# A change to a kernel

A Trainium2 kernel in Tile. Each change is traced through the code before it is run; then its result is given, and at the end why.

## The inputs

From the reference program:

~~~python
kernel_name = 'mk_prb_d2_jaxref_r4_7aa8d6'
~~~

The reference program's inputs, by name, type and shape:

~~~text
L0_attn_x: float32 [2, 2048, 256]
L0_attn_w_qkv: float32 [256, 768]
L0_attn_w_out: float32 [256, 256]
L0_ffn_w1: float32 [1024, 256]
L0_ffn_b1: float32 [1024]
L0_ffn_w2: float32 [256, 1024]
L0_ffn_b2: float32 [256]
L1_attn_time_mix_k: float32 [256]
L1_attn_time_mix_v: float32 [256]
L1_attn_time_mix_r: float32 [256]
L1_attn_W_k: float32 [256, 256]
L1_attn_W_v: float32 [256, 256]
L1_attn_W_r: float32 [256, 256]
L1_attn_W_o: float32 [256, 256]
L1_attn_time_decay: float32 [256]
L1_attn_time_first: float32 [256]
L1_ffn_router: float32 [256, 8]
L1_ffn_experts_gate: float32 [8, 256, 128]
L1_ffn_experts_up: float32 [8, 256, 128]
L1_ffn_experts_down: float32 [8, 128, 256]
L1_ffn_shared_gate: float32 [256, 256]
L1_ffn_shared_up: float32 [256, 256]
L1_ffn_shared_down: float32 [256, 256]
~~~

## The kernel

This version passes the check below. Parts that the changes do not touch are left out, as marked.

~~~python
from collections import deque
from contextlib import ExitStack, nullcontext
import numpy as np
import concourse.bass as bass
import concourse.tile as tile
from concourse import bass_isa, mybir
from concourse._compat import with_exitstack
from concourse.masks import make_identity
F32 = mybir.dt.float32
F32R = mybir.dt.float32r
F16 = mybir.dt.float16
I32 = mybir.dt.int32
# ... lines 13 to 15 left out
AX = mybir.AxisListType
PSUM = bass.MemoryType.PSUM
DRAM = bass.MemoryType.DRAM
B, T, C = 2, 2048, 256
NH, HD = 16, 16
HID = 1024
NE = 8
ED = 128
P = 128
CH = 512
NT = CH // P
NCHUNK = B * T // CH
CT = 256
N2 = CT // P
CPB = T // CH
VW = NH * 17 + 15
# ... lines 32 to 42 stand in the diff
SPQ = mybir.EngineType.SP
INPUTS = [
    "L0_attn_x", "L0_attn_w_qkv", "L0_attn_w_out", "L0_ffn_w1", "L0_ffn_b1", "L0_ffn_w2", "L0_ffn_b2",
# ... lines 46 to 50 left out
class Layer:
    def __init__(self, tc, io, out, ctx):
        self.tc, self.nc, self.io, self.out, self.ctx = tc, tc.nc, io, out, ctx
        self.V, self.S, self.G, self.PE = tc.nc.vector, tc.nc.scalar, tc.nc.gpsimd, tc.nc.tensor
        pool = lambda n, b, **k: ctx.enter_context(tc.tile_pool(name=n, bufs=b, **k))
# ... lines 56 to 66 stand in the diff
    def setup(self):
        V, G, c, dr = self.V, self.G, self.const, self.dr
        self.id32 = c("id32", [P, P])
        make_identity(self.nc, self.id32)
        self.mhalf = c("mhalf", [P, NT])
        G.memset(self.mhalf, -0.5)
        self.iota = c("iota", [P, NE])
        G.iota(self.iota, pattern=[[1, NE]], base=0, channel_multiplier=0, allow_small_or_imprecise_dtypes=True)
        self.iot = c("iot", [P, 40])
        G.iota(self.iot, pattern=[[1, 40]], base=0, channel_multiplier=0, allow_small_or_imprecise_dtypes=True)
# ... lines 77 to 81 left out
        self.xd = [dr.tile([CH, 2 * C], F16, name=f"xd{k}") for k in range(NCHUNK)]
        self.rd = [dr.tile([CH, C], F32, name=f"rd{k}") for k in range(NCHUNK)]
        self.x1d = [dr.tile([CH, C], F32, name=f"x1d{k}") for k in range(NCHUNK)]
        self.x2d = [dr.tile([CH, C], F32, name=f"x2d{k}") for k in range(NCHUNK)]
        self.cap = [CH * (b - a) for a, b in GROUPS]
        self.ntl = [-(-((2 * n + NE * (P - 1)) // P) // 2) * 2 for n in self.cap]
# ... lines 88 to 93 left out
        V = self.V
# ... lines 95 to 100 left out
        V = self.V
# ... lines 102 to 115 left out
    def split(self, hi, lo, src, s, eng=None):
        if eng is self.S:
            self.S.activation(hi, src, AF.Copy, scale=s)
        elif eng is self.G:
            self.G.tensor_scalar(hi, src, s, 1.0, ALU.mult, ALU.mult)
        else:
            self.V.tensor_scalar(hi, src, s, None, ALU.mult)
        self.V.scalar_tensor_tensor(lo, src, s, hi, ALU.mult, ALU.subtract)
    def weights_a(self, st, p0):
        nc, V, S, G, PE, io, c = self.nc, self.V, self.S, self.G, self.PE, self.io, self.const
# ... lines 126 to 143 left out
        for cc in range(2):
# ... lines 145 to 149 left out
        V.tensor_reduce(self.al1, w1, AX.X, ALU.add, apply_absolute_value=True)
        V.tensor_scalar(self.al1, self.al1, 1.0 / C, None, ALU.mult)
        al2 = c("al2", [P, 2])
        V.tensor_reduce(al2, w2, AX.X, ALU.add, apply_absolute_value=True)
# ... lines 154 to 166 left out
        self.sh = self.mulc(2.0**14, rh)
# ... lines 168 to 172 left out
        self.e0, self.r0 = self.pow2(self.amr[:, 2:3])
# ... lines 174 to 179 left out
    def weights_b(self, st):
        nc, V, S, G, PE, io, c = self.nc, self.V, self.S, self.G, self.PE, self.io, self.const
        wo = st.tile([P, 2, C], F32, name="wo")
# ... lines 183 to 196 left out
        gu = st.tile([P, NE + 2, 2, 2 * ED], F32, name="gu")
# ... lines 198 to 222 left out
        e1, r1 = self.pow2(m(3))
        self.wo = c("wo", [P, 2, 2, C], F16)
        self.split(self.wo[:, 0], self.wo[:, 1], wo, self.mulc(2.0**11, r1), S)
        self.so = self.mulc(2.0**6, self.r0)
        self.ou = self.mulc(2.0**-17, self.e0, e1)
# ... lines 228 to 237 left out
        self.gts = self.mulc(2.0**-12, e3)
        e4, r4 = self.pow2(m(8))
        ws4 = self.mulc(2.0**11, r4)
        self.fu = self.mulc(2.0**-8, e3, e3, e4)
# ... lines 242 to 259 left out
        self.gu = c("guw", [P, NE + 2, 2, 2, 2 * ED], F16)
# ... lines 261 to 265 left out
    def layernorm(self, x, xn, name):
        V, G, wk = self.V, self.G, self.sm
# ... lines 268 to 281 left out
    def mm3(self, out, lh, ll, rh, rl, start, stop, **k):
        n = len(lh)
        seq = [(lh[i], rh[i]) for i in range(n)] + [(ll[i], rh[i]) for i in range(n)] + [(lh[i], rl[i]) for i in range(n)]
        for i, (a, b) in enumerate(seq):
            self.PE.matmul(out, a, b, start=start and i == 0, stop=stop and i == len(seq) - 1, **k)
    def prepare(self, c, xp):
        nc, V, G = self.nc, self.V, self.G
        x = xp.tile([P, NT, C], F32, tag="x", name=f"x{c}", bufs=3)
        nc.sync.dma_start(x, self.io["L0_attn_x"].flatten_outer_dims()[c * CH : (c + 1) * CH].rearrange("(t p) d -> p t d", p=P))
        xn = xp.tile([P, NT, C], F32, tag="xn", name=f"xn{c}", bufs=1)
        self.layernorm(x, xn, f"a{c}")
        xhl = xp.tile([P, NT, 2 * C], F16, tag="xhl", name=f"xhl{c}")
        self.halves(xhl, xn)
        xT = xp.tile([P, 4, CH], F16, tag="xT", name=f"xT{c}")
# ... lines 296 to 301 left out
    def ffn_in(self, c, u, xp):
        S, PE = self.S, self.PE
        _, xT, h = self.s0[c]
        if u % 2 == 0:
            self.psh = self.psS.tile([P, 2, CH], F32, tag="s", name=f"psh{c}_{u}")
        ps = self.psh[:, u % 2]
        for k in range(4):
            PE.matmul(ps, self.s1T[:, k % 2, u * P : (u + 1) * P], xT[:, k], start=k == 0, stop=k == 3)
        hf = xp.tile([P, CH], F32, tag="hf", name=f"hf{c}_{u}", bufs=3)
        S.activation(hf, ps, AF.Gelu, bias=self.b1[:, u : u + 1], scale=self.al1[:, u : u + 1])
        self.split(h[:, u, 0], h[:, u, 1], hf, self.sh, self.G)
    def ffn_out(self, c, t, xp):
        V, G, PE = self.V, self.G, self.PE
        x, _, h = self.s0[c]
        ps = self.mtile(f"psr{c}_{t}")[:, 0:C]
        for u in range(8):
            for hl in range(2):
                PE.matmul(ps, h[:, u, hl, t * P : (t + 1) * P], self.s2T[:, u], start=u == 0 and hl == 0, stop=u == 7 and hl == 1)
# ... lines 320 to 322 left out
        self.nc.sync.dma_start(self.rd[c][t * P : (t + 1) * P], r)
    def stageA(self, c):
        nc, V, S, G, PE, wk = self.nc, self.V, self.S, self.G, self.PE, self.wk
        i = c % CPB
        ex = self.exact
# ... lines 328 to 340 stand in the diff
                load(t + 1)
            xT = xTs[t]
            kT = self.kv.tile([P, 4 * npk, P], SD, tag="kT", name=f"kT{nm}")
# ... lines 344 to 347 left out
            lh = [xT[:, cc] for cc in range(2)]
            ll = [xT[:, 2 + cc] for cc in range(2)]
            w = lambda hl, a, b: [self.wq[:, hl, cc, a:b] for cc in range(2)]
# ... lines 351 to 377 stand in the diff
                dup = lambda x: x.unsqueeze(2).to_broadcast([P, NH, 2, 16])
                V.tensor_copy(ks[:, :, 0:64].rearrange("p h (r e) -> p h r e", r=2)[:, :, :, 0:16], dup(rk))
# ... lines 380 to 386 stand in the diff
                    V.tensor_tensor(kr, kr, self.krun, ALU.max)
                self.krun = kr
                bd = self.sm.tile([P, NH], F32, tag="bd", name=f"bd{nm}")
                V.tensor_tensor(bd, n2[:, 0:NH], kr, ALU.add)
                V.tensor_tensor(self.bmax, self.bmax, bd, ALU.max)
# ... lines 392 to 398 stand in the diff
    def exact_rows(self, c, t, rq, rk, qT, kT, kTs):
        V, S, PE, wk = self.V, self.S, self.PE, self.wk
        nm = f"{c}_{t}"
        st = self.qk.bitcast(F32)
        qs, ks = st[:, 0], st[:, 1]
        V.tensor_scalar(qs[:, :, 0:16], rq, 0.25, None, ALU.mult)
        V.memset(qs[:, :, 16:17], 0.0)
        V.tensor_copy(ks[:, :, 0:16], rk)
        def turn(src, dsts, w):
            ps = self.mtile(f"psx{nm}_{w}")
            for g in range(4):
                PE.transpose(ps[:, g * P : (g + 1) * P], src[:, 4 * g : 4 * g + 4, :].rearrange("p a b -> p (a b)"), self.id32)
            for g, dst in enumerate(dsts):
                V.tensor_copy(dst, ps[:, g * P : (g + 1) * P])
        q = [x[:, 0, t * P : (t + 1) * P] for x in qT]
        turn(qs, q, 0)
        turn(ks, [kT[:, g] for g in range(4)], 1)
        tiles = [x for cc in range(c - c % CPB, c) for x in self.kTs[cc]] + kTs + [kT]
        m = self.sm.tile([P, NH, CPB + 1], F32, tag="xm", name=f"xm{nm}")
        V.memset(m, NEG)
        for h in range(NH):
            g, r = h // 4, slice(32 * (h % 4), 32 * (h % 4) + 32)
            past = tiles[:-1]
            for n in range(0, len(past), 4):
                ps = self.mtile(f"psm{nm}_{h}_{n}")
                k = min(4, len(past) - n)
                for j in range(k):
                    PE.matmul(ps[:, j * P : (j + 1) * P], q[g][r], past[n + j][r, g, :], start=True, stop=True)
# ... lines 427 to 433 stand in the diff
        V.tensor_scalar(qs[:, :, 16:17], qs[:, :, 16:17], -1.0, None, ALU.mult)
        turn(qs, q, 2)
    def slot(self, b, nh):
        return b if nh == 2 else b % 2 * 2 + b // 2
    def scores(self, blk, g, j, a):
        V, S, G, PE, wk = self.V, self.S, self.G, self.PE, self.wk
        c, t0, nq = blk
        c0, f0 = c - c % CPB, (c % CPB) * NT + t0
        kT = self.kTs[c0 + j // NT][j % NT]
        q0, qw, nh = max(0, j - f0) * P, nq * P, 2 * NT // nq
        s = self.psS.tile([P, nh, qw], F32, tag="s", name=f"s{c}_{t0}_{g}_{j}_{a}")
        for b in range(nh):
            h = nh * a + b
            r, n, m = (slice(32 * h, 32 * h + 32), g, 0) if self.exact else (slice(64 * (h % 2), 64 * (h % 2) + 64), 2 * g + h // 2, h // 2)
            PE.matmul(s[:, self.slot(b, nh), q0:], kT[r, n, :], self.qTs[c][g][r, m, t0 * P + q0 : t0 * P + qw], start=True, stop=True)
        if self.exact and j >= f0:
            sd = s[:, :, q0 : q0 + P]
            V.tensor_tensor(sd, sd, self.maskT.unsqueeze(1).to_broadcast([P, nh, P]), ALU.add)
        p = wk.tile([P, nh, qw], F32, tag="p", name=f"p{c}_{t0}_{g}_{j}_{a}", bufs=3)
        S.activation(p[:, :, q0:], s[:, :, q0:], AF.Exp)
        if j >= f0:
            pd = p[:, :, q0 : q0 + P]
            V.tensor_tensor(pd, pd, self.causal.unsqueeze(1).to_broadcast([P, nh, P]), ALU.mult)
        return p
    def weigh(self, blk, g, j, a, p):
        V, PE, wk = self.V, self.PE, self.wk
        c, t0, nq = blk
        c0, f0 = c - c % CPB, (c % CPB) * NT + t0
        nk, q0, qw, nh = f0 + nq, max(0, j - f0) * P, nq * P, 2 * NT // nq
        v = self.vs[c0 + j // NT][j % NT]
        if j == 0 and a == 0:
            self.pv = self.psPV.tile([P, CH], F32, tag="pv", name=f"pv{c}_{t0}_{g}")
            if g == 0:
                self.o = wk.tile([P, nq, C], F32, tag="o", name=f"o{c}_{t0}", bufs=1)
        pv, o = self.pv, self.o
        for b in range(nh):
# ... lines 470 to 479 stand in the diff
        p4 = ps[:, 0:qw].rearrange("p (t h e) -> p t h e", t=nq, e=32)
        rc = self.sm.tile([P, nq, 4], F32, tag="rc", name=f"rc{c}_{t0}_{g}")
        V.tensor_scalar(rc, p4[:, :, :, 16], 1e-30, None, ALU.max)
        V.reciprocal(rc, rc)
        for t in range(nq):
            V.tensor_tensor(
# ... lines 486 to 515 stand in the diff
        nm = f"{c}_{hf}"
        grp = next((k for k, (a, b) in enumerate(GROUPS) if a <= c < b), None)
        n0 = 0 if grp is None else (c - GROUPS[grp][0]) * NT + hf * N2
        t2 = lambda tag, shape=(P, 2, CT), dt=F32, bufs=1: wk.tile(list(shape), dt, tag=tag, name=f"{tag}{nm}", bufs=bufs)
        small = lambda n, sh, dt=F32: self.sm.tile(sh, dt, tag=n, name=f"{n}{nm}")
        rows = slice(hf * CT, (hf + 1) * CT)
        if (c, hf) in self.x1:
            x1 = self.x1[c, hf]
        else:
            x1 = t2("x1", (P, N2, C))
            nc.sync.dma_start(x1, self.x1d[c][rows].rearrange("(t p) d -> p t d", p=P))
        if n0 == 0:
            V.memset(self.cnt, 0.0)
# ... lines 529 to 550 stand in the diff
                PE.matmul(psr[:, t * NE : (t + 1) * NE], x32[:, cc, 1 + t * P : 1 + (t + 1) * P], self.rt[:, cc], start=cc == 0, stop=cc == 1)
        lg = psr[:, 0 : N2 * NE].rearrange("p (t e) -> p t e", e=NE)
        mx, pb, sm = small("rmx", [P, N2]), small("rpb", [P, N2, NE]), small("rsm", [P, N2])
        V.tensor_reduce(mx, lg, AX.X, ALU.max)
        bc = lambda x, n=NE: x.unsqueeze(2).to_broadcast([P, N2, n])
        V.tensor_tensor(pb, lg, bc(mx), ALU.subtract)
        S.activation(pb, pb, AF.Exp)
# ... lines 558 to 564 stand in the diff
            V.max_index(i8[:, t], m8[:, t], pb[:, t])
        tl = slice(n0, n0 + N2)
# ... lines 567 to 569 left out
        V.tensor_copy(cf, m8[:, :, 0:2])
        oh = small("roh", [P, N2 * 2, NE])
        ef = ei.rearrange("p t k -> p (t k)").unsqueeze(2).to_broadcast([P, N2 * 2, NE])
        V.tensor_tensor(oh, self.iota.unsqueeze(1).to_broadcast([P, N2 * 2, NE]), ef, ALU.is_equal)
# ... lines 574 to 633 stand in the diff
            V.scalar_tensor_tensor(d2[:, eh], po[:, eh], w_ap, kS[:, eh], ALU.add, ALU.subtract)
# ... lines 635 to 647 stand in the diff
        S.activation(d1, d1, AF.Exp, scale=-1.0)
# ... lines 649 to 692 stand in the diff
        p4 = ps.rearrange("p (t k n) -> p t k n", t=2, k=2)
# ... lines 694 to 700 stand in the diff
            V.tensor_tensor(th, th, p4[:, :, 1], ALU.mult)
        else:
            for t in range(2):
                V.scalar_tensor_tensor(th[:, t], th[:, t], coef[t], p4[:, t, 1], ALU.mult, ALU.mult)
        return th
# ... lines 706 to 709 left out
        return x.rearrange("p e a b c -> p (e a) b c") if len(x.shape) == 5 else x.rearrange("p e a b -> p (e a) b")
    def expert_turn(self, nm, th):
# ... lines 712 to 718 stand in the diff
        ps = self.mtile(f"psy{nm}")
        for t in range(2):
            tok = slice(t * P, (t + 1) * P)
            w = lambda hl: [self.expert(self.dn, ids[t])[:, hl]]
            self.mm3(ps[:, t * C : (t + 1) * C], [hT[:, 0, tok]], [hT[:, 1, tok]], w(0), w(1), True, True)
        return ps
    def dispatch(self, grp, nm, n0, oa, o4, xhl):
        V, G, PE = self.V, self.G, self.PE
        cap, SR = self.cap[grp], self.cap[grp] + P
        tl = slice(n0, n0 + N2)
        ei, rk = self.ei[:, tl], self.rk[:, tl]
        small = lambda n, sh, dt=F32: self.sm.tile(sh, dt, tag=n, name=f"{n}{nm}")
        ps = self.mtile(f"psrk{nm}")
        for m, mat in enumerate((self.below, self.ones)):
            PE.matmul(ps[:, m * N2 * NE : (m + 1) * N2 * NE], mat, oa.rearrange("p t e -> p (t e)"), start=True, stop=True)
        rr = small("rrr", [P, N2, NE])
        for t in range(N2):
            V.tensor_tensor(rr[:, t], ps[:, t * NE : (t + 1) * NE], self.cnt, ALU.add)
            V.tensor_tensor(self.cnt, self.cnt, ps[:, (N2 + t) * NE : (N2 + t + 1) * NE], ALU.add)
        for t in range(N2):
            V.tensor_tensor(o4[:, t], o4[:, t], rr[:, t].unsqueeze(1).to_broadcast([P, 2, NE]), ALU.mult)
        V.tensor_reduce(rk.rearrange("p t k -> p (t k)"), o4.rearrange("p t k e -> p (t k) e"), AX.X, ALU.add)
        V.tensor_scalar(rk, rk, float(cap - 1), None, ALU.min)
        po = small("rpo", [P, N2 * 2], I32)
        V.scalar_tensor_tensor(po, ei.rearrange("p t k -> p (t k)"), float(SR), rk.rearrange("p t k -> p (t k)"), ALU.mult, ALU.add)
        for t in range(N2):
            for k in range(2):
                G.indirect_dma_start(self.xsd[grp], bass.IndirectOffsetOnAxis(ap=po[:, 2 * t + k : 2 * t + k + 1], axis=0), xhl[:, t], None)
    def stageE(self, grp):
        nc, V, S, G, PE, wk = self.nc, self.V, self.S, self.G, self.PE, self.wk
        cap, SR, ntl = self.cap[grp], self.cap[grp] + P, self.ntl[grp]
        nt = cap // P
        one = lambda n, sh, dt=F32: self.cp.tile(sh, dt, tag=n, name=f"{n}{grp}{self.exact}")
# ... lines 752 to 757 left out
        V.tensor_tensor_scan(ic, self.ones1.to_broadcast([P, NE]), te, 0.0, ALU.mult, ALU.add)
        V.tensor_tensor(ex, ic, te, ALU.subtract)
        it = self.iot[:, 0:ntl].unsqueeze(2).to_broadcast([P, ntl, NE])
        b8 = lambda x: x.unsqueeze(1).to_broadcast([P, ntl, NE])
        ge, lt = (wk.tile([P, 40, NE], F32, tag="ys", name=f"{k}{grp}", bufs=2)[:, 0:ntl] for k in ("ege", "elt"))
# ... lines 763 to 769 stand in the diff
        V.tensor_reduce(ff[:, 0:ntl], lt, AX.X, ALU.add)
        V.tensor_copy(fi[:, 0:ntl], ff[:, 0:ntl])
        V.tensor_tensor(lt, it, b8(ex), ALU.subtract)
        V.tensor_scalar(te, self.iota, float(SR), None, ALU.mult)
        V.scalar_tensor_tensor(lt.rearrange("p a b -> p (a b)"), lt.rearrange("p a b -> p (a b)"), float(P), ge.rearrange("p a b -> p (a b)"), ALU.mult, ALU.mult)
        V.tensor_tensor(ge, ge, b8(te), ALU.mult)
        V.tensor_tensor(lt, lt, ge, ALU.add)
# ... lines 777 to 783 stand in the diff
        V.tensor_scalar(ex, ex, float(P), None, ALU.mult)
        pi = one(f"epi{grp}", [P, nt * 2], I32)
        ei = self.ei[:, 0:nt].rearrange("p t k -> p (t k)")
        for k in range(0, nt * 2, 8):
            V.tensor_tensor(lt[:, 0:8], b8(self.iota)[:, 0:8], ei[:, k : k + 8].unsqueeze(2).to_broadcast([P, 8, NE]), ALU.is_equal)
            V.tensor_tensor(lt[:, 0:8], lt[:, 0:8], b8(ex)[:, 0:8], ALU.mult)
            V.tensor_reduce(of[:, k : k + 8], lt[:, 0:8], AX.X, ALU.add)
# ... lines 791 to 797 stand in the diff
                n = min(8, ntl - i)
                _, self.off = nc.values_load_multi_w_load_instructions(oi[0:1, i : i + n], engines=[SPQ], min_val=0, max_val=NE * SR - P)
            xs[i] = wk.tile([P, 4, P], F16, tag="xe", name=f"xe{grp}_{i}", bufs=4)
# ... lines 801 to 809 stand in the diff
                    _, self.eid = nc.values_load_multi_w_load_instructions(fi[0:1, i : i + n], engines=[PEQ], min_val=0, max_val=NE - 1)
# ... lines 811 to 829 stand in the diff
            nc.sync.dma_start(x2, self.x2d[c][r : r + P])
            ys = []
            for k in range(2):
# ... lines 833 to 843 stand in the diff
        self.s0 = {}
        with tc.tile_pool(name="p0", bufs=1) as p0, tc.tile_pool(name="xp", bufs=2) as xp:
            with tc.tile_pool(name="wsta", bufs=1) as st:
                self.weights_a(st, p0)
                self.prepare(0, xp)
            with tc.tile_pool(name="wstb", bufs=1) as st:
                wb = self.weights_b(st)
                self.prepare(1, xp)
                z = st.tile([P, 2 * C], F16, name="z")
                V.memset(z, 0.0)
                self.zero = self.dr.tile([P, 2 * C], F16, name="zero")
                nc.sync.dma_start(self.zero, z)
                for c in range(NCHUNK):
                    for u in range(8):
# ... lines 858 to 860 left out
                        if u == 4 and c + 2 < NCHUNK:
# ... lines 862 to 875 left out
        G.affine_select(self.below, self.ones, pattern=[[1, P]], compare_op=ALU.is_ge, fill=0.0, base=-1, channel_multiplier=-1)
        self.causal = c("causal", [P, P])
        V.memset(self.causal, 1.0)
        G.affine_select(self.causal, self.causal, pattern=[[1, P]], compare_op=ALU.is_ge, fill=0.0, base=0, channel_multiplier=-1)
# ... lines 880 to 886 left out
        self.wk = self.ctx.enter_context(tc.tile_pool(name="work", bufs=1))
# ... lines 888 to 898 left out
        with tc.If(tight < 1):
            self.mask = c("mask", [P, P])
            V.memset(self.mask, 0.0)
            G.affine_select(self.mask, self.mask, pattern=[[-1, P]], compare_op=ALU.is_ge, fill=-1e30, base=0, channel_multiplier=1)
            self.maskT = c("maskT", [P, P])
            V.memset(self.maskT, 0.0)
            G.affine_select(self.maskT, self.maskT, pattern=[[1, P]], compare_op=ALU.is_ge, fill=-1e30, base=0, channel_multiplier=-1)
# ... lines 906 to 909 left out
    def ordered(self):
        e = mybir.EngineType
        names = {"p": e.PE, "a": e.Activation, "v": e.DVE, "g": e.Pool, "s": e.SP}
        return self.tc.manual_schedule(engines={names[x] for x in MANUAL}) if MANUAL else nullcontext()
# ... lines 914 to 980 stand in the diff
def rope_tables():
    inv = (np.float32(1.0) / np.float32(10000.0) ** (np.arange(0, HD, 2, dtype=np.float32) / np.float32(HD))).astype(np.float32)
# ... lines 983 to 990 left out
def kernel(**inputs):
# ... lines 992 to 996 left out
    io = {n: nc.dram_tensor(f"in_{n}", a.shape, mybir.dt.from_np(a.dtype), kind="ExternalInput").ap() for n, a in arrays.items()}
# ... lines 998 to 1002 left out
~~~

## The check

Each version is built for the chip and then run in the instruction-level simulator with its race detector on. The run must end, and the outputs must be finite and agree with the reference within bounds. A version can fail by a data race, a semaphore race, a deadlock, NaN or inf, wrong values, a read of memory that it has not written, or a refusal by the build. The simulator fills memory that was never written with NaN and refuses most reads of bytes that still belong to an earlier tile. Tile gives a tile its slot at its first write; tiles of one tag take their slots in the order in which the code first writes them, while other ready work may be reordered; a deadlock over slots is found when the kernel is built.

## Change 1, to the kernel above

~~~diff
--- before.py
+++ after.py
@@ -32,11 +32,21 @@
 EPS = 1e-5
 NEG = -3.0e38
 BOUND = 31.0
-LAG = 2
-PACE = 2000.0
-MINSTEP = 250
+LAG = 3
+PACE = 620.0
+MINSTEP = 60
 YB = 2
-MANUAL = ""
+MANUAL = "p"
+UNIT = 900.0
+HOLD = 3500.0
+LX = 1.0
+AE = 8
+AB = 4
+OTE = "v"
+HP = 1000
+HM = 0
+PVB = 1
+PMB = 3
 GROUPS = [(0, 4), (4, 7)]
 BLOCKS = [(c, 0, NT) for c in range(NCHUNK - 1)] + [(NCHUNK - 1, 0, N2), (NCHUNK - 1, N2, N2)]
 PEQ = mybir.EngineType.PE
@@ -56,11 +66,13 @@
         self.cp = pool("const", 1)
         self.sm = pool("small", 2)
         self.psS = pool("psS", 2, space=PSUM)
-        self.psPV = pool("psPV", 1, space=PSUM)
-        self.psM = pool("psM", 3, space=PSUM)
+        self.psPV = pool("psPV", PVB, space=PSUM)
+        self.psM = pool("psM", PMB, space=PSUM)
         self.dr = pool("dr", 1, space=DRAM)
+        self.slots, self.clock = [0.0] * PMB, 0.0
     def mtile(self, name, dt=F32):
         n = CH if dt == F32 else 2 * CH
+        self.slots[self.slots.index(min(self.slots))] = self.clock + HOLD
         return self.psM.tile([P, n], dt, tag="m", name=name)
     def const(self, name, shape, dt=F32):
         return self.cp.tile(shape, dt, tag=name, name=name)
@@ -328,13 +340,13 @@
         SD = F32 if ex else F16
         npk = 1 if ex else 2
         kTs, vs = [], []
-        qT = [wk.tile([P, npk, CH], SD, tag="qT", name=f"qT{c}_{g}", bufs=6) for g in range(4)]
+        qT = [wk.tile([P, npk, CH], SD, tag="qT", name=f"qT{c}_{g}", bufs=8) for g in range(4)]
         xTs = {}
         def load(t):
             xTs[t] = wk.tile([P, 4, P], F16, tag="xTa", name=f"xTa{c}_{t}", bufs=2)
             nc.sync.dma_start_transpose(xTs[t], self.xd[c][t * P : (t + 1) * P])
         load(0)
-        yield 0
+        yield 0, 0
         for t in range(NT):
             nm = f"{c}_{t}"
             if t + 1 < NT:
@@ -351,27 +363,27 @@
             pv = self.mtile(f"psv{nm}")
             self.mm3(pv[:, 0:C], lh, ll, w(0, 2 * C, 3 * C), w(1, 2 * C, 3 * C), True, True)
             S.activation(vh[:, :, 0:16], pv[:, 0:C].rearrange("p (h e) -> p h e", e=16), AF.Copy, scale=self.wqu)
-            yield 650
+            yield 650, 0
             ps = self.mtile(f"psqk{nm}")
             self.mm3(ps, lh, ll, w(0, 0, 2 * C), w(1, 0, 2 * C), True, True)
-            ra = wk.tile([P, CH], F32, tag="ra", name=f"ra{nm}", bufs=1)
+            ra = wk.tile([P, CH], F32, tag="ra", name=f"ra{nm}", bufs=2)
             rb = wk.tile([P, CH], F32, tag="rb", name=f"rb{nm}", bufs=1)
             pos = i * NT + t
             tab = lambda k: self.cs[:, k, pos, :].rearrange("p (e t) -> p e t", t=2).unsqueeze(1).to_broadcast([P, 2 * NH, 8, 2])
             r4 = lambda x: x.rearrange("p (h e t) -> p h e t", e=8, t=2)
             V.tensor_tensor(r4(ra), r4(ps), tab(0), ALU.mult)
             V.tensor_tensor(r4(rb), r4(ps)[:, :, :, ::-1], tab(1), ALU.mult)
-            rot = wk.tile([P, CH], F32, tag="rot", name=f"rot{nm}", bufs=2)
+            rot = ra
             G.tensor_tensor(rot, ra, rb, ALU.add)
-            yield 1300
+            yield 1300, 0
             rq = rot[:, 0:C].rearrange("p (h e) -> p h e", e=16)
             rk = rot[:, C:].rearrange("p (h e) -> p h e", e=16)
             if ex:
                 self.exact_rows(c, t, rq, rk, qT, kT, kTs)
             else:
-                S.activation(ra, rot, AF.Square)
+                S.activation(rb, rot, AF.Square)
                 n2 = self.sm.tile([P, 2 * NH], F32, tag="n2", name=f"n2{nm}")
-                V.tensor_reduce(n2, ra.rearrange("p (h e) -> p h e", e=16), AX.X, ALU.add)
+                V.tensor_reduce(n2, rb.rearrange("p (h e) -> p h e", e=16), AX.X, ALU.add)
                 kr = self.sm.tile([P, NH], F32, tag="kr", name=f"kr{nm}")
                 G.partition_all_reduce(kr, n2[:, NH:], P, bass_isa.ReduceOp.max)
                 qs, ks = self.qk[:, 0], self.qk[:, 1]
@@ -380,7 +392,7 @@
                 V.tensor_tensor(ks[:, :, 16:32], rk, ks[:, :, 0:16], ALU.subtract)
                 flat = lambda x: x.rearrange("p h e -> p (h e)")
                 nc.sync.dma_start_transpose(kT, flat(ks))
-                yield 0
+                yield 0, 0
                 V.tensor_scalar(qs[:, :, 0:32].rearrange("p h (r e) -> p h r e", r=2), dup(rq), 0.25, None, ALU.mult)
                 V.scalar_tensor_tensor(qs[:, :, 32:48], rq, 0.25, qs[:, :, 0:16], ALU.mult, ALU.subtract)
                 if pos > 0:
@@ -392,7 +404,7 @@
                 V.tensor_scalar(qs[:, :, 48:49], bd.unsqueeze(2), -0.125, None, ALU.mult)
                 for g in range(4):
                     nc.sync.dma_start_transpose(qT[g][:, :, t * P : (t + 1) * P], flat(qs)[:, g * 256 : (g + 1) * 256])
-            yield 0
+            yield 0, 0
             kTs.append(kT)
             vs.append(v)
         self.kTs[c], self.vs[c], self.qTs[c] = kTs, vs, qT
@@ -427,7 +439,7 @@
                 V.tensor_reduce(m[:, h, n // 4 : n // 4 + 1], ps[:, 0 : k * P], AX.X, ALU.max)
             ps = self.mtile(f"psd{nm}_{h}")
             PE.matmul(ps[:, 0:P], q[g][r], kT[r, g, :], start=True, stop=True)
-            ra = wk.tile([P, P], F32, tag="ra", name=f"xd{nm}_{h}", bufs=1)
+            ra = wk.tile([P, P], F32, tag="rb", name=f"xd{nm}_{h}", bufs=1)
             V.tensor_tensor(ra, ps[:, 0:P], self.mask, ALU.add)
             V.tensor_reduce(m[:, h, CPB : CPB + 1], ra, AX.X, ALU.max)
         V.tensor_reduce(qs[:, :, 16:17], m, AX.X, ALU.max)
@@ -470,10 +482,13 @@
             k = nh * a + b
             h, r = 4 * g + k, 32 * k
             PE.matmul(pv[r : r + 32, q0:qw], v[:, 17 * h : 17 * h + 32], p[:, self.slot(b, nh), q0:], start=j == 0, stop=j == nk - 1, skip_group_check=True)
-        if j < nk - 1 or nh * (a + 1) < 4:
-            return
+    def finish(self, blk, g, pv, o):
+        V, PE, wk = self.V, self.PE, self.wk
+        c, t0, nq = blk
+        qw = nq * P
         oT = wk.tile([P, CH], F32, tag="oT", name=f"oT{c}_{t0}_{g}", bufs=1)
         V.tensor_copy(oT[:, 0:qw], pv[:, 0:qw])
+        yield 0, 2000
         ps = self.mtile(f"pso{c}_{t0}_{g}")
         for t in range(nq):
             PE.transpose(ps[:, t * P : (t + 1) * P], oT[:, t * P : (t + 1) * P], self.id32)
@@ -486,30 +501,36 @@
                 o[:, t, 64 * g : 64 * g + 64].rearrange("p (h e) -> p h e", e=16), p4[:, t, :, 0:16],
                 rc[:, t].unsqueeze(2).to_broadcast([P, 4, 16]), ALU.mult,
             )
+        yield 430, 0
     def stageC(self, blk, o):
         nc, V, S, PE, wk = self.nc, self.V, self.S, self.PE, self.wk
         c, t0, nq = blk
         keep = blk == BLOCKS[-1]
         if keep:
             x1 = self.x1[c, t0 // N2] = wk.tile([P, N2, C], F32, tag="x1", name=f"x1{c}_{t0}", bufs=1)
-        for t in range(nq):
-            rows = slice((t0 + t) * P, (t0 + t + 1) * P)
-            r = wk.tile([P, C], F32, tag="r0", name=f"r0{c}_{t0}_{t}", bufs=2)
-            nc.sync.dma_start(r, self.rd[c][rows])
-            oT = wk.tile([P, 2, 2 * P], F16, tag="oTs", name=f"oTs{c}_{t0}_{t}", bufs=1)
-            ps = self.mtile(f"psoc{c}_{t0}_{t}")
-            for cc in range(2):
-                PE.transpose(ps[:, cc * P : (cc + 1) * P], o[:, t, cc * P : (cc + 1) * P], self.id32)
-            self.split(oT[:, 0], oT[:, 1], ps[:, 0:C], self.so, S)
-            yield 250
-            ps = self.mtile(f"psx1{c}_{t0}_{t}")[:, 0:C]
-            f = lambda hl: [oT[:, hl, cc * P : (cc + 1) * P] for cc in range(2)]
-            w = lambda hl: [self.wo[:, hl, cc] for cc in range(2)]
-            self.mm3(ps, f(0), f(1), w(0), w(1), True, True)
-            V.scalar_tensor_tensor(x1[:, t] if keep else r, ps, self.ou, r, ALU.mult, ALU.add)
-            if not keep:
-                nc.sync.dma_start(self.x1d[c][rows], r)
-            yield 650
+        yield 0, 3000
+        f = lambda hl: [oT[:, hl, cc * P : (cc + 1) * P] for cc in range(2)]
+        w = lambda hl: [self.wo[:, hl, cc] for cc in range(2)]
+        for t in range(nq + 1):
+            if t > 0:
+                oT, r = late
+            if t < nq:
+                r1 = wk.tile([P, C], F32, tag="r0", name=f"r0{c}_{t0}_{t}", bufs=2)
+                nc.sync.dma_start(r1, self.rd[c][(t0 + t) * P : (t0 + t + 1) * P])
+                oT1 = wk.tile([P, 2, 2 * P], F16, tag="oTs", name=f"oTs{c}_{t0}_{t}", bufs=2)
+                ps = self.mtile(f"psoc{c}_{t0}_{t}")
+                for cc in range(2):
+                    PE.transpose(ps[:, cc * P : (cc + 1) * P], o[:, t, cc * P : (cc + 1) * P], self.id32)
+                self.split(oT1[:, 0], oT1[:, 1], ps[:, 0:C], self.so, S)
+                late = oT1, r1
+                yield 250, (3000 if t == 0 else 0)
+            if t > 0:
+                ps = self.mtile(f"psx1{c}_{t0}_{t - 1}")[:, 0:C]
+                self.mm3(ps, f(0), f(1), w(0), w(1), True, True)
+                V.scalar_tensor_tensor(x1[:, t - 1] if keep else r, ps, self.ou, r, ALU.mult, ALU.add)
+                if not keep:
+                    nc.sync.dma_start(self.x1d[c][(t0 + t - 1) * P : (t0 + t) * P], r)
+                yield 650, 1500
     def stageD(self, c, hf):
         nc, V, S, G, PE, wk = self.nc, self.V, self.S, self.G, self.PE, self.wk
         first = c % CPB == 0 and hf == 0
@@ -529,22 +550,40 @@
         if first:
             V.memset(self.carry, 0.0)
             V.memset(self.carry[:, 0, :], NEG)
-        yield 0
-        xn = t2("xn2", (P, N2, C))
+        yield 0, 5000
+        xn = t2("eR", (P, N2, C))
         self.layernorm(x1, xn, f"b{nm}")
         xhl = t2("xhl2", (P, N2, 2 * C), F16)
         self.halves(xhl, xn)
         xT = t2("xT2", (P, 4, CT), F16)
         for t in range(N2):
             nc.sync.dma_start_transpose(xT[:, :, t * P : (t + 1) * P], xhl[:, t])
-        yield 0
-        yield 0
+        yield 0, 0
         x32 = t2("x32", (P, 2, 1 + CT))
         V.tensor_copy(x32[:, :, 0:1], self.carry[:, 2].unsqueeze(2))
         G.tensor_tensor(x32[:, :, 1:], xT[:, 0:2], xT[:, 2:4], ALU.add)
         V.tensor_copy(self.carry[:, 2].unsqueeze(2), x32[:, :, CT:])
-        yield 0
-        yield 0
+        prev = x32[:, :, 0:CT]
+        df = t2("d1")
+        G.tensor_tensor(df, x32[:, :, 1:], prev, ALU.subtract)
+        f = lambda x: x.rearrange("p a b -> p (a b)")
+        yield 0, 12000
+        pg = [self.mtile(f"psg{nm}_{k}") for k in range(2)]
+        for k in range(2):
+            for u in range(2):
+                us = slice(u * P, (u + 1) * P)
+                self.mm3(
+                    pg[k][:, u * CT : (u + 1) * CT], [self.gu[:, NE + k, 0, cc, us] for cc in range(2)],
+                    [self.gu[:, NE + k, 1, cc, us] for cc in range(2)], [xT[:, cc] for cc in range(2)], [xT[:, 2 + cc] for cc in range(2)], True, True,
+                )
+            yield 1300, 0
+        th = t2("d2")
+        S.activation(f(th), pg[0], AF.Tanh, scale=self.gts)
+        V.scalar_tensor_tensor(f(th), f(th), 1.0, pg[0], ALU.add, ALU.mult)
+        V.tensor_tensor(f(th), f(th), pg[1], ALU.mult)
+        hT = t2("sh", (P, 2, 2, CT), F16)
+        self.split(f(hT[:, 0]), f(hT[:, 1]), f(th), 2.0**-26, S)
+        yield 0, 2000
         psr = self.mtile(f"pslg{nm}")
         for t in range(N2):
             for cc in range(2):
@@ -558,7 +597,7 @@
         V.tensor_reduce(sm, pb, AX.X, ALU.add)
         V.reciprocal(sm, sm)
         V.tensor_tensor(pb, pb, bc(sm), ALU.mult)
-        yield 200
+        yield 50, 0
         m8, i8 = small("rm8", [P, N2, 8]), small("ri8", [P, N2, 8], U32)
         for t in range(N2):
             V.max(m8[:, t], pb[:, t])
@@ -574,60 +613,42 @@
         oa = small("roa", [P, N2, NE], F16)
         o4 = oh.rearrange("p (t k) e -> p t k e", k=2)
         V.tensor_tensor(oa, o4[:, :, 0], o4[:, :, 1], ALU.add)
-        yield 0
-        yield 0
-        if grp is None:
-            cw = small("rcw", [P, N2, NE])
-            for t in range(N2):
-                V.tensor_tensor(o4[:, t], o4[:, t], m8[:, t, 0:2].unsqueeze(2).to_broadcast([P, 2, NE]), ALU.mult)
-            V.tensor_tensor(cw, o4[:, :, 0], o4[:, :, 1], ALU.add)
-            xe = [xT[:, :, t * P : (t + 1) * P] for t in range(N2)]
-            xo = xn
-            for e in range(NE):
-                ids = [e, e]
-                th = self.expert_in(f"{nm}_{e}", xe, ids, [cw[:, t, e : e + 1] for t in range(N2)])
-                yield 1300
-                hT = self.expert_turn(f"{nm}_{e}", th)
-                yield 250
-                ps = self.expert_out(f"{nm}_{e}", hT, ids)
-                f = lambda x: x.rearrange("p a b -> p (a b)")
-                V.scalar_tensor_tensor(f(xo), ps, self.fu, f(x1 if e == 0 else xo), ALU.mult, ALU.add)
-                yield 650
-            x1 = xo
-        else:
-            self.dispatch(grp, nm, n0, oa, o4, xhl)
-        yield 100
-        prev = x32[:, :, 0:CT]
-        df = t2("d1")
-        G.tensor_tensor(df, x32[:, :, 1:], prev, ALU.subtract)
         kS, vS, eR = t2("kS"), t2("vS"), t2("eR")
-        f = lambda x: x.rearrange("p a b -> p (a b)")
-        for m, (n, dst) in enumerate((("k", kS), ("v", vS), ("r", eR))):
+        def mix(m):
+            n = "kvr"[m]
             ms = wk.tile([P, 2, 2, CT], F16, tag="ms", name=f"ms{nm}{n}", bufs=2)
             mf = wk.tile([P, 2, CT], F32, tag="so", name=f"mf{nm}{n}", bufs=1)
             for cc in range(2):
                 V.scalar_tensor_tensor(mf[:, cc], df[:, cc], self.tm[:, m, cc : cc + 1], prev[:, cc], ALU.mult, ALU.add)
             self.split(ms[:, 0], ms[:, 1], mf, self.ssm, G)
-            yield 0
+            return ms
+        ms = [mix(0), mix(1)]
+        yield 0, 5000
+        for m, (n, dst) in enumerate((("k", kS), ("v", vS), ("r", eR))):
             ps = self.mtile(f"ps{n}{nm}")
             w = self.wT[n]
             for eh in range(2):
                 es = slice(eh * P, (eh + 1) * P)
                 self.mm3(
                     ps[:, eh * CT : (eh + 1) * CT], [w[:, 0, cc, es] for cc in range(2)], [w[:, 1, cc, es] for cc in range(2)],
-                    [ms[:, 0, cc] for cc in range(2)], [ms[:, 1, cc] for cc in range(2)], True, True,
+                    [ms[m][:, 0, cc] for cc in range(2)], [ms[m][:, 1, cc] for cc in range(2)], True, True,
                 )
             if n == "r":
                 V.tensor_scalar(f(eR), ps, self.nku, 88.0, ALU.mult, ALU.min)
                 S.activation(eR, eR, AF.Exp)
             else:
                 S.activation(f(dst), ps, AF.Copy, scale=self.ku)
-            yield 1300
-        Pt, Qt = t2("Pt", (P, 2, 1 + CT)), t2("Qt", (P, 2, 1 + CT))
+            if m == 0:
+                ms.append(mix(2))
+            yield 1300, (5000 if m == 1 else 0)
+        if grp is not None:
+            self.dispatch(grp, nm, n0, oa, o4, xhl)
+            yield 100, 0
+        Pt, Qt = t2("x32", (P, 2, 1 + CT)), t2("Qt", (P, 2, 1 + CT))
         V.tensor_copy(Pt[:, :, 0:1], self.carry[:, 0].unsqueeze(2))
         V.tensor_copy(Qt[:, :, 0:1], self.carry[:, 1].unsqueeze(2))
         po = Pt[:, :, 0:CT]
-        d1, d2, so, sn = t2("d1"), t2("d2"), t2("so"), t2("sn")
+        d1, d2, so, sn = t2("d1"), t2("d2"), t2("so"), kS
         for eh in range(2):
             w_ap, u_ap = self.dec[:, eh : eh + 1], self.fst[:, eh : eh + 1]
             V.tensor_tensor_scan(Pt[:, eh, 1:], w_ap.to_broadcast([P, CT]), kS[:, eh], Pt[:, eh, 0:1], ALU.add, ALU.max)
@@ -635,13 +656,13 @@
             V.tensor_scalar(d1[:, eh], kS[:, eh], u_ap, None, ALU.add)
         V.tensor_copy(self.carry[:, 0].unsqueeze(2), Pt[:, :, CT:])
         V.tensor_tensor(d1, po, d1, ALU.subtract)
-        yield 0
+        yield 0, 0
         V.tensor_scalar(sn, d2, 0.0, 30.0, ALU.max, ALU.min)
         S.activation(sn, sn, AF.Exp, scale=-1.0)
         V.tensor_scalar(d2, d2, 0.0, -30.0, ALU.min, ALU.max)
         S.activation(d2, d2, AF.Exp)
         G.tensor_tensor(sn, sn, vS, ALU.mult)
-        yield 0
+        yield 0, 0
         V.tensor_scalar(so, d1, 0.0, -30.0, ALU.min, ALU.max)
         S.activation(so, so, AF.Exp)
         V.tensor_scalar(d1, d1, 0.0, 30.0, ALU.max, ALU.min)
@@ -649,44 +670,48 @@
         for eh in range(2):
             V.tensor_tensor_scan(Qt[:, eh, 1:], d2[:, eh], sn[:, eh], Qt[:, eh, 0:1], ALU.mult, ALU.add)
         V.tensor_copy(self.carry[:, 1].unsqueeze(2), Qt[:, :, CT:])
-        yield 0
+        yield 0, 0
         G.tensor_tensor(vS, d1, vS, ALU.mult)
         V.scalar_tensor_tensor(f(d1), f(so), 1e-9, f(d1), ALU.add, ALU.add)
         V.scalar_tensor_tensor(f(d1), f(eR), 1.0, f(d1), ALU.add, ALU.mult)
         V.tensor_tensor(so, so, Qt[:, :, 0:CT], ALU.mult)
         V.reciprocal(d1, d1)
         G.tensor_tensor(so, so, vS, ALU.add)
-        yield 0
+        yield 0, 0
         V.tensor_tensor(so, so, d1, ALU.mult)
-        yh, yl = t2("d2", dt=F32R), t2("sn", dt=F32R)
+        yh, yl = t2("d2", dt=F32R), t2("kS", dt=F32R)
         V.tensor_copy(yh, so)
         V.tensor_tensor(yl, so, yh.bitcast(F32), ALU.subtract)
-        pg = [self.mtile(f"psg{nm}_{k}") for k in range(2)]
-        for k in range(2):
-            for u in range(2):
-                us = slice(u * P, (u + 1) * P)
-                self.mm3(
-                    pg[k][:, u * CT : (u + 1) * CT], [self.gu[:, NE + k, 0, cc, us] for cc in range(2)],
-                    [self.gu[:, NE + k, 1, cc, us] for cc in range(2)], [xT[:, cc] for cc in range(2)], [xT[:, 2 + cc] for cc in range(2)], True, True,
-                )
-        th = t2("kS")
-        S.activation(f(th), pg[0], AF.Tanh, scale=self.gts)
-        V.scalar_tensor_tensor(f(th), f(th), 1.0, pg[0], ALU.add, ALU.mult)
-        V.tensor_tensor(f(th), f(th), pg[1], ALU.mult)
-        yield 2600
-        hT = t2("ms", (P, 2, 2, CT), F16, 2)
-        self.split(f(hT[:, 0]), f(hT[:, 1]), f(th), 2.0**-26, S)
-        yield 0
+        if grp is None:
+            cw = small("rcw", [P, N2, NE])
+            for t in range(N2):
+                V.tensor_tensor(o4[:, t], o4[:, t], m8[:, t, 0:2].unsqueeze(2).to_broadcast([P, 2, NE]), ALU.mult)
+            V.tensor_tensor(cw, o4[:, :, 0], o4[:, :, 1], ALU.add)
+            xe = [xT[:, :, t * P : (t + 1) * P] for t in range(N2)]
+            coef = lambda e: [cw[:, t, e : e + 1] for t in range(N2)]
+            eth = self.expert_in(f"{nm}_0", xe, [0, 0], coef(0))
+            yield 1400, 2500
+            for e in range(NE):
+                ehT = self.expert_turn(f"{nm}_{e}", eth)
+                yield 250, 0
+                if e + 1 < NE:
+                    eth = self.expert_in(f"{nm}_{e + 1}", xe, [e + 1, e + 1], coef(e + 1))
+                    yield 1400, 0
+                ps = self.expert_out(f"{nm}_{e}", ehT, [e, e])
+                V.scalar_tensor_tensor(f(x1), ps, self.fu, f(x1), ALU.mult, ALU.add)
+                yield 650, 1500
+        else:
+            yield 0, 14000
         acc = self.mtile(f"acc{nm}")
         for t in range(N2):
             tok = slice(t * P, (t + 1) * P)
             a = acc[:, t * C : (t + 1) * C]
             self.mm3(a, [hT[:, 0, u, tok] for u in range(2)], [hT[:, 1, u, tok] for u in range(2)], [self.dn[:, NE + u, 0] for u in range(2)], [self.dn[:, NE + u, 1] for u in range(2)], t == 0, False, skip_group_check=True)
             self.mm3(a, [yh[:, u, tok] for u in range(2)], [yl[:, u, tok] for u in range(2)], [self.wyo[:, 0, u] for u in range(2)], [self.wyo[:, 1, u] for u in range(2)], False, True, skip_group_check=True)
-        V.scalar_tensor_tensor(f(xn), acc, self.fu, f(x1), ALU.mult, ALU.add)
+        V.scalar_tensor_tensor(f(x1), acc, self.fu, f(x1), ALU.mult, ALU.add)
         dst = self.out.flatten_outer_dims()[c * CH : (c + 1) * CH] if grp is None else self.x2d[c]
-        nc.sync.dma_start(dst[rows].rearrange("(t p) d -> p t d", p=P), xn)
-        yield 2600
+        nc.sync.dma_start(dst[rows].rearrange("(t p) d -> p t d", p=P), x1)
+        yield 2600, 0
     def expert_in(self, nm, xs, ids, coef=None):
         V, S, wk = self.V, self.S, self.wk
         ps = self.mtile(f"pse{nm}")
@@ -694,7 +719,7 @@
         for t in range(2):
             w = lambda hl: [self.expert(self.gu, ids[t])[:, hl, cc] for cc in range(2)]
             self.mm3(ps[:, t * C : (t + 1) * C], [xs[t][:, cc] for cc in range(2)], [xs[t][:, 2 + cc] for cc in range(2)], w(0), w(1), True, True)
-        th = wk.tile([P, 2, P], F32, tag="eth", name=f"eth{nm}", bufs=2)
+        th = wk.tile([P, 2, P], F32, tag="eth", name=f"eth{nm}", bufs=3)
         S.activation(th, p4[:, :, 0], AF.Tanh, scale=self.gts)
         V.scalar_tensor_tensor(th, th, 1.0, p4[:, :, 0], ALU.add, ALU.mult)
         if coef is None:
@@ -712,7 +737,7 @@
         ps = self.mtile(f"pth{nm}")
         for t in range(2):
             self.PE.transpose(ps[:, t * P : (t + 1) * P], th[:, t], self.id32)
-        hT = self.wk.tile([P, 2, 2 * P], F16, tag="ehT", name=f"ehT{nm}", bufs=2)
+        hT = self.wk.tile([P, 2, 2 * P], F16, tag="ehT", name=f"ehT{nm}", bufs=3)
         self.split(hT[:, 0], hT[:, 1], ps[:, 0 : 2 * P], 2.0**-26, self.S)
         return hT
     def expert_out(self, nm, hT, ids):
@@ -763,7 +788,7 @@
         V.tensor_tensor(lt, it, b8(ic), ALU.is_lt)
         V.tensor_tensor(ge, it, b8(ex), ALU.is_ge)
         V.tensor_tensor(ge, ge, lt, ALU.mult)
-        yield 0
+        yield 0, 0
         ff, fi = one("eff", [P, 40]), one("efi", [P, 40], I32)
         of, oi = one("eof", [P, 40]), one("eoi", [P, 40], I32)
         V.tensor_tensor(lt, ge, b8(self.iota), ALU.mult)
@@ -777,7 +802,7 @@
         V.tensor_reduce(of[:, 0:ntl], lt, AX.X, ALU.add)
         V.tensor_copy(oi[:, 0:ntl], of[:, 0:ntl])
         V.tensor_tensor(ti, te, n8, ALU.add)
-        yield 0
+        yield 0, 0
         _, at = nc.values_load_multi_w_load_instructions(ti[0:1, 0:NE], engines=[SPQ], min_val=0, max_val=NE * SR - P)
         for e in range(NE):
             nc.sync.dma_start(self.xsd[grp][bass.ds(at[e], P), :], self.zero)
@@ -791,7 +816,7 @@
         V.tensor_tensor(pi, of[:, 0 : nt * 2], self.rk[:, 0:nt].rearrange("p t k -> p (t k)"), ALU.add)
         cf = one(f"ecf{grp}", [P, nt * 2])
         V.tensor_copy(cf, self.cf[:, 0:nt].rearrange("p t k -> p (t k)"))
-        yield -1
+        yield -1, 0
         xs = {}
         def load(i):
             if i % 8 == 0:
@@ -801,9 +826,9 @@
             nc.sync.dma_start_transpose(xs[i], self.xsd[grp][bass.ds(self.off[i % 8], P), :])
         for i in range(2):
             load(i)
-        yield 0
-        hs = None
-        for i in range(0, ntl + 2, 2):
+        yield 0, 9000
+        th, hT, ids = {}, {}, {}
+        for i in range(0, ntl + 4, 2):
             if i < ntl:
                 if i % 8 == 0:
                     n = min(8, ntl - i)
@@ -811,19 +836,20 @@
                 for k in (i + 2, i + 3):
                     if k < ntl:
                         load(k)
-                ids = [self.eid[(i + t) % 8] for t in range(2)]
-                th = self.expert_in(f"{grp}_{i}", [xs.pop(i), xs.pop(i + 1)], ids)
-                yield 1400
-            if hs is not None:
-                j, tp, idp = hs
-                hT = self.expert_turn(f"{grp}_{j}", tp)
-                yield 250
-                ps = self.expert_out(f"{grp}_{j}", hT, idp)
+                ids[i] = [self.eid[(i + t) % 8] for t in range(2)]
+                th[i] = self.expert_in(f"{grp}_{i}", [xs.pop(i), xs.pop(i + 1)], ids[i])
+                yield 1400, 0
+            j = i - 2
+            if 0 <= j < ntl:
+                hT[j] = self.expert_turn(f"{grp}_{j}", th.pop(j))
+                yield 250, 0
+            j = i - 4
+            if 0 <= j < ntl:
+                ps = self.expert_out(f"{grp}_{j}", hT.pop(j), ids.pop(j))
                 ys = wk.tile([P, 2, C], F32, tag="ys", name=f"ys{grp}_{j}", bufs=2)
                 S.activation(ys.rearrange("p a b -> p (a b)"), ps, AF.Copy, scale=self.fu)
                 nc.sync.dma_start(self.yd[grp][j * P : (j + 2) * P].rearrange("(t p) d -> p t d", p=P), ys)
-                yield 650
-            hs = (i, th, ids)
+                yield 650, 0
         for n in range(nt):
             c, r = GROUPS[grp][0] + n // NT, (n % NT) * P
             x2 = wk.tile([P, C], F32, tag="x2", name=f"x2{grp}_{n}", bufs=2)
@@ -833,11 +859,11 @@
                 y = wk.tile([P, C], F32, tag=f"yg{k}", name=f"yg{k}{grp}_{n}", bufs=YB)
                 G.indirect_dma_start(y, None, self.yd[grp], bass.IndirectOffsetOnAxis(ap=pi[:, 2 * n + k : 2 * n + k + 1], axis=0))
                 ys.append(y)
-            yield 0
+            yield 0, 0
             for k in range(2):
                 V.scalar_tensor_tensor(x2, ys[k], cf[:, 2 * n + k : 2 * n + k + 1], x2, ALU.mult, ALU.add)
             nc.sync.dma_start(self.out.flatten_outer_dims()[c * CH + r : c * CH + r + P], x2)
-            yield 0
+            yield 0, 0
     def run(self):
         tc, nc, V, G = self.tc, self.nc, self.V, self.G
         self.setup()
@@ -914,67 +940,83 @@
     def body(self, exact):
         self.exact = exact
         self.kTs, self.vs, self.qTs = {}, {}, {}
+        self.clock, self.slots = 0.0, [0.0] * PMB
         for _ in self.stageA(0):
             pass
-        first, rest, side = deque(), deque(), deque()
-        nxt = None
-        def step():
-            qs = [first] if first else [q for q in (rest, side) if q]
-            if not qs:
+        first, rest, side, nxt = deque(), deque(), deque(), deque()
+        add = lambda q, g: q.append([g, 0.0])
+        def step(q):
+            if not q or q[0][1] > self.clock or min(self.slots) > self.clock:
                 return None
-            self.turn += 1
-            q = qs[self.turn % len(qs)]
-            r = next(q[0], None)
+            r = next(q[0][0], None)
             if r is None:
                 q.popleft()
-                return 0
-            if r < 0:
+                return 0.0
+            cost, wait = r
+            if cost < 0:
                 side.append(q.popleft())
-                return 0
-            return r
+                return 0.0
+            self.clock += cost
+            q[0][1] = self.clock + wait * LX
+            return cost
+        def fill():
+            self.turn += 1
+            for q in (first, (rest, side)[self.turn % 2], (side, rest)[self.turn % 2]):
+                r = step(q)
+                if r is not None:
+                    return r
+            return None
         def weigh(blk, g, j, a, p):
             self.weigh(blk, g, j, a, p)
             c, t0, nq = blk
-            if g == 3 and (a + 1) * (2 * NT // nq) == 4 and j == (c % CPB) * NT + t0 + nq - 1:
-                (rest if blk == BLOCKS[-1] else first).append(self.stageC(blk, self.o))
-                rest.extend(self.stageD(c, h) for h in range(t0 // N2, (t0 + nq) // N2))
+            if j < (c % CPB) * NT + t0 + nq - 1 or (a + 1) * 2 < nq:
+                return
+            add(first, self.finish(blk, g, self.pv, self.o))
+            if g == 3:
+                add(rest if blk == BLOCKS[-1] else first, self.stageC(blk, self.o))
+                for h in range(t0 // N2, (t0 + nq) // N2):
+                    add(rest, self.stageD(c, h))
                 for k, (_, b) in enumerate(GROUPS):
                     if b == c + 1:
-                        rest.append(self.stageE(k))
+                        add(rest, self.stageE(k))
         self.turn, self.x1 = 0, {}
         late, credit = [], 0.0
         for blk in [(c, 0, NT) for c in range(NCHUNK)] if exact else BLOCKS:
             c, t0, nq = blk
             nk = (c % CPB) * NT + t0 + nq
             units = [(g, j, a) for g in range(4) for j in range(nk) for a in range(nq // 2)]
-            last = (c + 1) % CPB == 0
-            begin = len(units) - 2 * nk + 12 if last else 2
-            steps = 18
-            nxt = self.stageA(c + 1) if c + 1 < NCHUNK else None
-            done = 0
+            begin = len(units) - 2 * nk + AB if (c + 1) % CPB == 0 else 2
+            steps, done = 4 * NT + 1, 0
+            if c + 1 < NCHUNK and t0 + nq == NT:
+                add(nxt, self.stageA(c + 1))
             for n, (g, j, a) in enumerate(units):
                 late.append((blk, g, j, a, self.scores(blk, g, j, a)))
                 if len(late) > LAG:
                     weigh(*late.pop(0))
-                if nxt is not None and n >= begin:
-                    want = (n - begin + 1) * steps / (len(units) - begin - 3)
-                    while done < want:
-                        next(nxt, None)
+                q0 = max(0, j - (nk - nq)) * P
+                self.clock += UNIT * (nq * P - q0) / (nq * P)
+                credit = min(credit + PACE, 6000.0)
+                if nxt and n >= begin:
+                    want = (n - begin + 1) * steps / max(1, len(units) - begin - AE)
+                    while nxt and done < want:
+                        r = step(nxt)
+                        if r is None:
+                            break
+                        credit -= max(r, MINSTEP)
                         done += 1
-                credit += PACE
                 while credit > 0:
-                    r = step()
+                    r = fill()
                     if r is None:
-                        credit = 0.0
                         break
                     credit -= max(r, MINSTEP)
-            if nxt is not None:
-                for _ in nxt:
-                    pass
+            while nxt:
+                if step(nxt) is None:
+                    self.clock += 200.0
         while late:
             weigh(*late.pop(0))
-        while step() is not None:
-            pass
+        while first or rest or side:
+            if fill() is None:
+                self.clock += 200.0
 @with_exitstack
 def emit(ctx: ExitStack, tc: tile.TileContext, io, out):
     Layer(tc, io, out, ctx).run()
~~~

### Trace

1. Hunks in order.
- Constants: `LAG` 2→3, `PACE`, `MINSTEP`, `MANUAL = "p"` (PE order fixed); new `UNIT`, `HOLD`, `LX`, `AE`, `AB`, `PVB=1`, `PMB=3`.
- Pools psPV and psM take their sizes from constants; `mtile` keeps a model in `slots`.
- stageA: tag qT 6→8, ra 1→2, `rot = ra`, and Square goes into rb. exact_rows moves its [P, P] tile to tag rb. Yields become pairs.
- weigh: the tail moves into the generator `finish` (oT, transposes, o).
- stageC: software pipelined, oTs 1→2.
- stageD: xn on tag eR, gate matmuls earlier, hT on tag sh, Pt on x32, `sn = kS`, yl on kS, result accumulated in x1, experts and dispatch moved later.
- expert_in / expert_turn: eth and ehT 2→3. stageE becomes a three-deep pipeline.
- body: queues with ready times, `step(q)` and `fill()`.

2. PSUM. psM had 3 buffers and psPV 1, and both are unchanged. An s tile [P, 2, 512] F32 is 4 KiB, two banks, times 2 = 4 banks. 4+1+3 = 8 banks. Closed by `PVB = 1`, `PMB = 3`.

3. stageA. Does `rot = ra` break? `G.tensor_tensor(rot, ra, rb, ALU.add)` is elementwise in place. The later reads of rq and rk come from ra, and Square overwrites rb after the add has read it. `V.tensor_reduce(n2, rb...)` reads what Square wrote. In exact_rows a tile of tag rb follows the last use of the old rb. All three operands on G are in SBUF. This closes.

4. stageD tags. xn (eR) is read last by `self.halves(xhl, xn)`, before eR is written in trip m=2. df (d1) and prev (x32) are read last by `mix(2)`, appended in trip m=0, before Pt and d1 are first written. In trip 0 `mix(2)` takes the ms slot of `mix(0)` after the k matmuls are issued. th (d2) is read by the split into hT (sh) before d2 is written. hT lives in its own tag to the acc matmuls.

5. `sn = kS`: the printed scans, d2 and d1 read kS before `V.tensor_scalar(sn, d2, ...)`. yl takes tag kS after the Qt scan has read sn. x1 is updated elementwise, then stored by `nc.sync.dma_start(dst[rows]..., x1)`. These names close.

6. stageC. In trip t=0 it makes oT1 and sets `late`. In t=1 `oT, r = late` unpacks trip 0's pair before the new one replaces it; the lambda `f` reads oT at call time, so it gets trip 0's tile. In t=4 only the second half runs. Two slots each for r0 and oTs hold both live tiles. Unless `keep` is set, every row of the block in x1d[c] is written, provided the whole generator has been run.

7. stageE. With `range(0, ntl + 4, 2)`, at i=4 expert_in(4), turn(2) and out(0) run. The last i = ntl+2 gives j = ntl-2 for out. th and hT are popped by the right key. eid is turned into a list at i, so a later reload does not alter ids. Operands close; the register lifetime of ids over the deeper pipeline lies in left-out lines.

8. Generator order. The only link from stageC to stageD is x1d: stageC writes `nc.sync.dma_start(self.x1d[c][...], r)`, and stageD, before its first yield, issues `nc.sync.dma_start(x1, self.x1d[c][rows]...)`. Tile derives dependencies from the order in which the code traces accesses, so the write must be traced first. Who ensures that now?
The old code had `qs = [first] if first else [...]`: nothing in rest ran while first was non-empty. The new code has `for q in (first, (rest, side)[...], (side, rest)[...])` and goes on to the next queue when `step(q)` is None. `step` returns None also when `q[0][1] > self.clock`, that is, when first is not empty but waiting.

9. First block by hand: blk (0, 0, 4), nk=4, units = 4·4·2 = 32. With LAG 3, units 29, 30 and 31 are still in `late` when the loop ends. Block 1 weighs them at n=0, 1, 2. At n=2, g=3, j=3, a=1: the return test has 3 < 3 false and (2)·2 < 4 false. So finish goes to first, then stageC(0) to first, and stageD(0,0) and stageD(0,1) to rest. Rest was empty before: no earlier block and no stageE exists (GROUPS end at 4 and 7).

10. Does something else hold stageD(0,0)? Its entry is `[g, 0.0]`, so the ready time has passed. When first reaches finish(g=3), the step needs `min(self.slots) <= self.clock`. It executes `V.tensor_copy(oT...)`, makes no mtile, and yields `0, 2000`. Cost 0 leaves the clock alone, the head's ready time becomes clock+2000, and slots stay as they were, so the slot test still passes. With credit left after subtracting 60, the next `fill()` gets None from first and calls step(rest) whichever way `turn` falls.

11. Could credit prevent it? Block 0 adds 32·620 = 19840. stageA(1) takes 4·(650+1300) = 7800 plus small steps at 60, and three finishes take about 430 each plus 60s. Credit is kept when a fill breaks on None, up to 6000, so thousands remain. If credit did run out exactly there, the next unit adds 620 and at most 900 of unit time against the 2000 wait. stageC then has `yield 0, 3000` and `yield 250, 3000` besides, each opening the same gap. stageA(2)'s 17 steps are spread over 54 units and cannot fill it.

12. So stageD(0,0) starts while stageC(0) has not executed its first segment. `(0, 0) in self.x1` is false (only the keep block fills it), so the x1d[0] load for rows 0..255 is traced with no preceding write. The earliest write comes in stageC after `self.mm3(ps, f(0), f(1), ...)` for t-1 = 0. Tile can order that later write after the read, not the reverse. The DRAM tile x1d[0] is unwritten at that point: `dr.tile` makes the name only, and the printed setup has no fill. Exact and normal bodies share this queue code, so the body traced first has this fault; a second body would meet it too, unless it is masked by the first body's traced write.

13. Deferred pv copy: psPV has one slot and `finish` may be traced after weigh has begun the next g. PE's fixed order puts those matmuls before the old transposes if the backlog is long, and oT has one slot. A slot cycle would need copy(g) waiting on transposes(g-1) traced after the matmuls of g+1. In block 0 the two waits are short against 8 units per g, so it is possible later but not shown. If the builder treated the early read as waiting on a slot given only by the later write, the same fault would show as a hang; the Trainium skill does not say.

14. Ranking: the unwritten read of x1d[0] follows from the static queue arithmetic at the first block and does not depend on engine timing. The pv/oT cycle is only possible. The forecast is a read of memory nobody has written, surfacing on the load in stageD(0,0).

Verdict before the run: it reads memory that it has not written, or goes out of bounds (chance of passing: 10 in 100).

### Result

The version deadlocked.

~~~text
DeadlockException: Deadlock detected!
Tile x20_2_13096 (needed by I-13097, InstDMACopy from kernel.py::856) is waiting for a slot of tag 'x2' of pool 'work' (bufs=2); all of that tag's slots are held by x20_0_13059, x20_1_13072.
Tile x322_1_7747 (needed by I-7749, InstTensorCopy from kernel.py::648) is waiting for a slot of tag 'x32' of pool 'work' (bufs=1); all of that tag's slots are held by x322_1_6830.
Tile ms2_1r_7551 (needed by I-7555, InstTensorScalarPtr from kernel.py::132) is waiting for a slot of tag 'ms' of pool 'work' (bufs=2); all of that tag's slots are held by ms2_1k_7441, ms2_1v_7447.
Tile pv4_0_2_7283 (needed by I-7284, InstMatmult from kernel.py::484) is waiting for a slot of tag 'pv' of pool 'psPV' (bufs=1); all of that tag's slots are held by pv4_0_1_7120.
Tile p4_0_2_1_1_7280 (needed by I-7281, InstActivation from kernel.py::465) is waiting for a slot of tag 'p' of pool 'work' (bufs=3); all of that tag's slots are held by p4_0_2_0_0_7208, p4_0_2_0_1_7216, p4_0_2_1_0_7272.
Tile oT4_0_1_7522 (needed by I-7523, InstTensorCopy from kernel.py::490) is waiting for a slot of tag 'oT' of pool 'work' (bufs=1); all of that tag's slots are held by oT4_0_0_7478.
Tile xTa6_1_7622 (needed by I-7623, InstDmaTransposeAnt from kernel.py::347) is waiting for a slot of tag 'xTa' of pool 'work' (bufs=2); all of that tag's slots are held by xTa5_3_7158, xTa6_0_7535.
Tile r04_0_0_7723 (needed by I-7724, InstDMACopy from kernel.py::519) is waiting for a slot of tag 'r0' of pool 'work' (bufs=2); all of that tag's slots are held by r03_0_2_7252, r03_0_3_7334.
Tile x13_0_8016 (needed by I-8017, InstDMACopy from kernel.py::547) is waiting for a slot of tag 'x1' of pool 'work' (bufs=1); all of that tag's slots are held by x12_1_6743.
If the tiles on a line above must be live at the same time, raise bufs= for their tag or give some of them another tag.
  line 1041, in kernel: with tile.TileContext(nc, schedule_with_timeline_sim=True) as tc:
~~~

## Trying a fix

Step 13's cycle: I-7284 (`pv4_0_2`) needs `pv4_0_1` copied by I-7523, which needs `oT4_0_0_7478` transposed, later in PE's fixed order; `finish` queued unboundedly. The patch bounds that backlog. Steps 8 to 12 found the same missing order between `first` and `rest`; a gate supplies it.

~~~diff
--- before.py
+++ after.py
@@ -942,14 +942,20 @@
         self.kTs, self.vs, self.qTs = {}, {}, {}
         self.clock, self.slots = 0.0, [0.0] * PMB
+        self.put = self.got = self.mark = 0
         for _ in self.stageA(0):
             pass
         first, rest, side, nxt = deque(), deque(), deque(), deque()
-        add = lambda q, g: q.append([g, 0.0])
+        def add(q, g):
+            if q is first:
+                self.put += 1
+            q.append([g, 0.0, self.put if q is rest else 0])
         def step(q):
-            if not q or q[0][1] > self.clock or min(self.slots) > self.clock:
+            if not q or q[0][2] > self.got or q[0][1] > self.clock or min(self.slots) > self.clock:
                 return None
             r = next(q[0][0], None)
             if r is None:
                 q.popleft()
+                if q is first:
+                    self.got += 1
                 return 0.0
             cost, wait = r
@@ -972,5 +978,9 @@
             if j < (c % CPB) * NT + t0 + nq - 1 or (a + 1) * 2 < nq:
                 return
+            while self.got < self.mark:
+                if step(first) is None:
+                    self.clock += 200.0
             add(first, self.finish(blk, g, self.pv, self.o))
+            self.mark = self.put
             if g == 3:
                 add(rest if blk == BLOCKS[-1] else first, self.stageC(blk, self.o))
~~~

Before a finish is queued, the previous one is fully traced, so its transposes precede the PV matmuls two groups later. Entries of `rest` wait for every earlier entry of `first`, so the x1d writes precede their loads, and the last block's `stageC` follows its `finish`. `first` never waits on `rest`, so the new loop ends. A remaining risk is a slot cycle over `ys` if the two `stageE` generators overlap. Chance of passing: 77 in 100.

The patched version passed the check.

The pass agrees with the reading that bounding the `finish` backlog removes the slot cycle; the patched version was not run on a chip. The patch cures the fault and orders little more than needed: a new `finish` waits for the whole previous one and for any `stageC` queued ahead of that one, without filler work, though the last matmuls of that `stageC` need not come first. No run tested the bound or the `rest` gate alone. Two overlapping `stageE` generators would still share single slots such as `efi`; the pass does not show whether they overlap.

## Why change 1 failed

The rule comes from the message and the task's text: a tile waits for a slot of its tag until the earlier holder is released. `MANUAL = "p"` adds that the PE keeps traced order, so a release that a PE instruction waits for must not need a PE instruction traced later than that one. Before the change, `weigh` traced copy and transposes at once, ahead of the next group's matmuls, and `qs = [first] if first else` kept `stageD` behind `stageC`.

On a chip. The build stops while the instructions are being ordered, so no program exists and nothing reaches a chip.

The trace in hindsight. Step 13 named the exact cycle, then dropped it: "the two waits are short against 8 units per g, so it is possible later but not shown". It looked only at block 0, where no `stageC` is queued ahead.

At block 4, again 8 units per g, `finish` of the last group of block 3 and `stageC` of block 3 stand first. Their waits are 2000 + 3000 + 3000 + 4·1500 = 14000. From n=2, where that `stageC` is queued, to the matmul on which the build stopped, traced at n=19, units advance the clock by only 675+2025+4500+2475 = 9675. Costs of filled steps add to that, so this shows a danger to trace, not certainty.

Step 14 also ranked a simulator read first, though slot deadlocks stop the build earlier.

The `x1d` fault of steps 8 to 12 was never reached by a run and stays likely. Step 8 is wrong that `x1d` is the only link from `stageC` to `stageD`: the last block passes its rows through `self.x1`. It also missed that this block's `stageC`, put into `rest`, could be traced before the `finish` that writes `self.o`. The patched version does not have it: each entry of `rest` waits until `self.got` covers the entries put into `first` before it.

To carry over. When a change defers a tile's release copy or its transposes into a work queue while fixing PE order, trace which later matmul on the same tag would find no free slot and is traced before that release can happen, at the block with the fewest units per group and the longest backlog ahead. A cycle found this way stops the build, so weigh it before faults that only a run can meet.
